# A change to a kernel

A Trainium2 kernel in raw Bass. Each change is traced through the code before it is run; then its result is given, and at the end why.

## The inputs

The reference program's inputs, by name, type and shape:

~~~text
L0_attn_x: float32 [2, 512, 512]
L0_attn_Wq: float32 [4096, 512]
L0_attn_Wk: float32 [1024, 512]
L0_attn_Wv: float32 [1024, 512]
L0_attn_Wo: float32 [512, 4096]
L0_attn_q_norm_w: float32 [128]
L0_attn_k_norm_w: float32 [128]
L0_ffn_gate_w: int32 [1376, 512]
L0_ffn_gate_s: float32 [1376]
L0_ffn_up_w: int32 [1376, 512]
L0_ffn_up_s: float32 [1376]
L0_ffn_down_w: int32 [512, 1376]
L0_ffn_down_s: float32 [512]
~~~

## The kernel

This version passes the check below. Parts that the changes do not touch are left out, as marked.

~~~python
import math
from contextlib import ExitStack
import concourse.bass as bass
from concourse import mybir
F32 = mybir.dt.float32
F32R = mybir.dt.float32r
I32 = mybir.dt.int32
ALU = mybir.AluOpType
ACT = mybir.ActivationFunctionType
AX_X = mybir.AxisListType.X
P = 128
BATCH, SEQ, DM = 2, 512, 512
TOK = BATCH * SEQ
HEADS, KV_HEADS, HD = 32, 8, 128
GROUP = HEADS // KV_HEADS
DFF = 1376
NT = TOK // P
TB = SEQ // P
NC = DM // P
QW = GROUP * HD
KVW = 2 * HD
TILES = KV_HEADS * NT
FULL = DFF // P
REST = DFF - FULL * P
NF = FULL + 1
RMS_EPS, LN_EPS = 1e-6, 1e-5
SCALE = HD / math.sqrt(HD)
SLOPE0 = 2 ** (-2 ** (-(math.log2(HEADS) - 3)))
SLOPES = [SLOPE0 * SLOPE0 ** i for i in range(GROUP)]
MASKED = 1e30 * 2 ** KV_HEADS
HUGE = 3.0e38
STEPS = KV_HEADS * BATCH * GROUP
SCAN = 3 * DFF * DM // (P * STEPS)
NARROW = 2.0 ** 12
WIDTH = [P * (i + 1) for i in range(TB)]
COL = [sum(WIDTH[:i]) for i in range(TB)]
SCORES = sum(WIDTH)
BANKS = [[0], [1, 3], [2]]
PT_COL = {0: 0, 1: SEQ, 3: SEQ + 384, 2: 2 * SEQ}
PT_WIDTH = {j: SEQ - P * j for j in range(TB)}
BANK_COL = [0, SEQ, 2 * SEQ]
BANK_WIDTH = [sum(PT_WIDTH[j] for j in bank) for bank in BANKS]
def block_kernel(nc, xT, x, wq, wkv, wo, q_norm, k_norm, gate_up, gate_up_rest, down, down_rest,
                 gate_s, gate_s_rest, up_s, up_s_rest, down_s, ffn_weights, out):
    ctx = ExitStack()
    with ctx:
        def sem(name):
            return ctx.enter_context(nc.semaphore(name))
        def tensor(stack, name, shape, dt=F32):
            return stack.enter_context(nc.sbuf_tensor(name, shape, dt))
        h = tensor(ctx, "h", [P, NT, DM])
        ident = tensor(ctx, "ident", [P, P])
# ... lines 53 to 80 left out
        oT_hi = tensor(attn, "oT_hi", [P, BATCH, GROUP, SEQ], F32R)
        oT_lo = tensor(attn, "oT_lo", [P, BATCH, GROUP, SEQ], F32R)
# ... lines 83 to 96 left out
        ffn = ExitStack()
# ... lines 98 to 101 left out
        down_scale = tensor(ffn, "down_scale", [P, DM])
# ... lines 103 to 106 left out
        hT_hi = tensor(ffn, "hT_hi", [P, NC, TOK], F32R)
        hT_lo = tensor(ffn, "hT_lo", [P, NC, TOK], F32R)
        act_hi = tensor(ffn, "act_hi", [P, NF, SEQ], F32R)
        act_lo = tensor(ffn, "act_lo", [P, NF, SEQ], F32R)
        down_raw = [tensor(ffn, f"down_raw{s}", [P, DM], I32) for s in range(2)]
        down_f = [tensor(ffn, f"down_f{s}", [P, DM]) for s in range(2)]
        down_hi = tensor(ffn, "down_hi", [P, NF, DM], F32R)
        down_lo = tensor(ffn, "down_lo", [P, NF, DM], F32R)
        silu = [tensor(ffn, f"silu{s}", [P, SEQ]) for s in range(2)]
        gated = [tensor(ffn, f"gated{s}", [P, SEQ]) for s in range(2)]
        y = [tensor(ffn, f"y{n}", [P, DM]) for n in range(TB)]
        ffn.close()
        bank = [ctx.enter_context(nc.psum_tensor(f"bank{i}", [P, 512], F32)) for i in range(8)]
        score_bank = bank[0:2]
        q_bank, kv_bank, o_bank, wo_bank = bank[2], bank[3], bank[6], bank[7]
        tr_bank = bank[4:6]
        x_in, kv_in, q_in, wo_in, norm_in = (sem(f"{n}_in") for n in ("x", "kv", "q", "wo", "norm"))
        xT_in = [sem(f"xT_in{b}") for b in range(BATCH)]
        rest_in, scales_in, y_out = (sem(n) for n in ("rest_in", "scales_in", "y_out"))
        gu_in, down_in = [sem(f"gu_in{s}") for s in range(2)], [sem(f"down_in{s}") for s in range(2)]
        consts_made = sem("consts_made")
        apart = sem("apart")
        consts, bias_ready, k_scale_ready = sem("consts"), sem("bias_ready"), sem("k_scale_ready")
# ... lines 130 to 140 left out
        o_done, oT_hi_ready, oT_ready = sem("o_done"), sem("oT_hi_ready"), sem("oT_ready")
        wo_done, added = sem("wo_done"), sem("added")
        stats_ready, var_ready, var_eps_ready, ln_rstd_ready, ln_done = (
            sem(n) for n in ("stats_ready", "var_ready", "var_eps_ready", "ln_rstd_ready", "ln_done"))
        hT_done, hT_hi_ready, hT_ready = sem("hT_done"), sem("hT_hi_ready"), sem("hT_ready")
        scan_in, scanned, row_max_ready, row_max_done, weight_max_ready, narrow_ready = (
            sem(n) for n in ("scan_in", "scanned", "row_max_ready", "row_max_done", "weight_max_ready", "narrow_ready"))
        gu_hi_ready, gu_ready, rest_hi_ready, rest_ready = (
            sem(n) for n in ("gu_hi_ready", "gu_ready", "rest_hi_ready", "rest_ready"))
        down_f_ready, down_hi_ready, down_ready = sem("down_f_ready"), sem("down_hi_ready"), sem("down_ready")
        gate_done, up_done, silu_ready, gated_ready = sem("gate_done"), sem("up_done"), sem("silu_ready"), sem("gated_ready")
        act_hi_ready, act_ready = sem("act_hi_ready"), sem("act_ready")
        y_done, y_scaled, y_added, y_ready = sem("y_done"), sem("y_scaled"), sem("y_added"), sem("y_ready")
        def wait(engine, semaphore, value):
            if not isinstance(value, int) or value > 0:
                engine.wait_ge(semaphore, value)
        def wait_apart(engine, semaphore, value):
            engine.wait_ge(semaphore, value)
            engine.sem_inc(apart, 1)
        def f32(ap):
            return ap.bitcast(F32)
        block = ctx.enter_context(nc.Block())
        @block.sync
        def _(sp):
# ... lines 165 to 178 left out
            def load_scan(step):
                sp.wait_ge(scanned, step + 1)
                sp.dma_start(scan_raw[:], ffn_weights[bass.ds(step + 1, 1), :, :].rearrange("s p n -> (s p) n")).then_inc(scan_in, 16)
# ... lines 182 to 198 left out
            for n in range(4):
                load_scan(STEPS - 8 + n)
            sp.wait_ge(wow_ready, KV_HEADS)
            sp.wait_ge(q_done, TILES)
            sp.dma_start(gu_rest_raw[:].rearrange("p a c f -> p (a c f)"), gate_up_rest).then_inc(rest_in, 16)
            def load_pair(b, pair):
                for s in range(2):
                    wait(sp, gu_ready, FULL * b + 2 * pair + s - 1)
                    sp.dma_start(gu_raw[s][:].rearrange("p a c f -> p (a c f)"),
                                 gate_up[bass.ds(2 * pair + s, 1), :, :].rearrange("j p n -> (j p) n")).then_inc(gu_in[s], 16)
            def load_down(pair):
                for s in range(2):
                    wait(sp, down_f_ready, 2 * pair + s - 1)
                    sp.dma_start(down_raw[s][:], down[bass.ds(2 * pair + s, 1), :, :].rearrange("j p d -> (j p) d")).then_inc(down_in[s], 16)
            load_pair(0, 0)
            sp.dma_start(gate_scale[:, 0:FULL], gate_s).then_inc(scales_in, 16)
            sp.dma_start(gate_scale[0:REST, FULL:NF], gate_s_rest).then_inc(scales_in, 16)
            sp.dma_start(up_scale[:, 0:FULL], up_s).then_inc(scales_in, 16)
            sp.dma_start(up_scale[0:REST, FULL:NF], up_s_rest).then_inc(scales_in, 16)
            sp.dma_start(down_scale[:], down_s.partition_broadcast(P)).then_inc(scales_in, 16)
            for n in range(4, 7):
                load_scan(STEPS - 8 + n)
            sp.wait_ge(added, TILES)
            load_down(0)
            with sp.Fori(1, FULL // 2) as pair:
                load_pair(0, pair)
                load_down(pair)
            sp.wait_ge(down_f_ready, FULL - 1)
            sp.dma_start(down_raw[0][0:REST, :], down_rest).then_inc(down_in[0], 16)
            load_pair(1, 0)
            for n in range(TB):
                sp.wait_ge(y_ready, n + 1)
                sp.dma_start(out[n, :, :], y[n][:]).then_inc(y_out, 16)
            with sp.Fori(1, FULL // 2) as pair:
                load_pair(1, pair)
            for n in range(TB):
                sp.wait_ge(y_ready, TB + n + 1)
                sp.dma_start(out[TB + n, :, :], y[n][:]).then_inc(y_out, 16)
            sp.wait_ge(y_out, 16 * NT)
        LEAD = 5
        def has_tile(last, b, n):
            return not last or 4 * b + n + LEAD < NT
        def tile_row(b, n):
            return 1 - b if n < 3 else b
        @block.tensor
        def _(pe):
            def product(dst, a_hi, a_lo, b_hi, b_lo, first, last):
                nc.tensor.matmul(dst, a_hi, b_lo, start=first, stop=False)
                nc.tensor.matmul(dst, a_lo, b_hi, start=False, stop=False)
                return nc.tensor.matmul(dst, a_hi, b_hi, start=False, stop=last)
# ... lines 249 to 260 left out
            def transpose_qk(tile, k_bank):
                pe.wait_ge(normed, tile + 1)
                for i in range(GROUP):
                    last = nc.tensor.transpose(tr_bank[1][:, i * P:(i + 1) * P], qk[:, i, :], ident[:])
                last.then_inc(qT_done, 1)
                pe.wait_ge(v_ready, tile + 1)
                nc.tensor.transpose(k_bank[:, KVW:KVW + P], qk[:, GROUP, :], ident[:]).then_inc(kT_done, 1)
# ... lines 268 to 280 left out
                cols = slice(PT_COL[j], PT_COL[j] + PT_WIDTH[j])
                return product(o_bank[:, j * P:SEQ], v_hi[:, b, j, :], v_lo[:, b, j, :],
                               pT_hi[:, cols], pT_lo[:, cols], j == 0, j == 2)
            def project_out(tile, b, n, half):
                if half == 0:
                    wait(pe, added, tile)
                q = slice(n * P, (n + 1) * P)
                for i in (2 * half, 2 * half + 1):
                    last = product(wo_bank[:], oT_hi[:, b, i, q], oT_lo[:, b, i, q],
                                   wo_hi[:, i, :], wo_lo[:, i, :], i == 0, i == GROUP - 1)
                if half == 1:
                    last.then_inc(wo_done, 1)
            def group(g, first, last):
                for b in range(BATCH):
                    for n in range(GROUP):
# ... lines 296 to 333 left out
                        if has_prev:
                            if n == 0:
                                pe.wait_ge(oT_ready, 8 * g + 4 * b)
                                if b == 1:
                                    pe.wait_ge(wow_ready, g + 1)
                            project_out(k - 4, 1 - b, n, 0)
                        if has_next:
                            transpose_qk(k + LEAD, kv_bank)
                        if has_prev:
                            project_out(k - 4, 1 - b, n, 1)
            first_q = [q_bank, score_bank[0], score_bank[1], o_bank]
            first_kv = [kv_bank, wo_bank, tr_bank[0], kv_bank]
            pe.wait_ge(consts, 2)
# ... lines 347 to 373 left out
            group(KV_HEADS - 1, False, True)
            def transpose_h(t):
                pe.wait_ge(ln_done, t + 1)
                wait(pe, hT_ready, t - 1)
                for c in range(NC):
                    last = nc.tensor.transpose(tr_bank[t % 2][:, c * P:(c + 1) * P], h[:, t, c * P:(c + 1) * P], ident[:])
                last.then_inc(hT_done, 1)
            pe.wait_ge(oT_ready, 8 * KV_HEADS)
            for n in range(GROUP):
                project_out(TILES - 4 + n, 1, n, 0)
                project_out(TILES - 4 + n, 1, n, 1)
                transpose_h(n)
                if n == 0:
                    pe.wait_ge(row_max_ready, 1)
                    nc.tensor.transpose(score_bank[0][0:1, 0:P], row_max[:], ident[:]).then_inc(row_max_done, 1)
            def feed_forward(has_lo):
                def hidden(b, banks, weights_hi, weights_lo, rows):
                    tok = slice(SEQ * b, SEQ * (b + 1))
                    for a, done in ((0, gate_done), (1, up_done)):
                        dst = banks[a][0:rows, :]
                        for c in range(NC):
                            nc.tensor.matmul(dst, weights_hi[:, a, c, :], hT_lo[:, c, tok], start=c == 0, stop=False)
                            if has_lo:
                                nc.tensor.matmul(dst, weights_lo[:, a, c, :], hT_hi[:, c, tok], start=False, stop=False)
                            last = nc.tensor.matmul(dst, weights_hi[:, a, c, :], hT_hi[:, c, tok], start=False, stop=c == NC - 1)
                        last.then_inc(done, 1)
                def hidden_pair(b, pair):
                    for s in range(2):
                        pe.wait_ge(gu_ready, FULL * b + 2 * pair + s + 1)
                        wait(pe, gated_ready, NF * b + 2 * pair + s - 1)
                        hidden(b, (bank[s], bank[2 + s]), gu_hi[s], gu_lo[s], P)
                def down_tile(b, n):
                    dst = bank[6 + n % 2][:]
                    for j in range(NF):
# ... lines 408 to 412 left out
                        last = nc.tensor.matmul(dst, act_hi[0:rows, j, q], down_hi[0:rows, j, :], start=False, stop=j == NF - 1)
                    last.then_inc(y_done, 1)
                for b in range(BATCH):
                    pe.wait_ge(hT_ready, TB * b + TB)
                    hidden_pair(b, 0)
                    with pe.Fori(1, FULL // 2) as pair:
                        hidden_pair(b, pair)
                    pe.wait_ge(rest_ready, 1)
                    wait(pe, y_scaled, TB * b)
                    hidden(b, bank[6:8], gu_rest_hi, gu_rest_lo, REST)
                    if b == 0:
                        for n in range(TB):
                            transpose_h(TB + n)
                    pe.wait_ge(down_ready, NF)
                    pe.wait_ge(act_ready, NF * b + NF)
                    for n in range(TB):
                        if n >= 2:
                            pe.wait_ge(y_scaled, TB * b + n - 1)
                        down_tile(b, n)
            pe.wait_ge(narrow_ready, 1)
            is_narrow = pe.value_load(narrow[0:1, 0:1], min_val=0, max_val=1)
            with pe.If(is_narrow == 0):
# ... lines 435 to 438 left out
        def _(act):
            def hi(dst, src):
                return nc.scalar.activation(dst, src, ACT.Copy)
            def split_kv(g):
# ... lines 443 to 472 left out
            def split_pT(k, which):
                act.wait_ge(pT_done, 3 * k + which + 1)
                hi(pT_hi[:, BANK_COL[which]:BANK_COL[which] + BANK_WIDTH[which]],
                   tr_bank[which % 2][:, 0:BANK_WIDTH[which]]).then_inc(pT_hi_ready, 1)
            def group(g, first, last):
                for b in range(BATCH):
                    for n in range(GROUP):
                        k = 8 * g + 4 * b + n
                        has_next = has_tile(last, b, n)
                        has_scores = not (last and b == 1 and n == GROUP - 1)
                        wait(act, o_done, k)
                        split_pT(k, 0)
                        split_pT(k, 1)
                        if has_next:
                            tile_squares(k + LEAD, q_bank, kv_bank)
                        split_pT(k, 2)
                        if has_next and n < 3:
                            tile_v(tile_row(b, n), (n + 1) % TB, kv_bank)
                        if has_scores:
                            for i in range(3):
                                exponentials(k + 1, i)
                        act.wait_ge(o_done, k + 1)
                        if has_next and n == 3:
                            tile_v(tile_row(b, n), (n + 1) % TB, kv_bank)
                        hi(oT_hi[:, b, n, :], o_bank[:]).then_inc(oT_hi_ready, 1)
                        if has_scores:
                            exponentials(k + 1, 3)
                        if b == 0 and n == 2 and not last:
                            split_kv(g + 1)
                        if has_next:
                            tile_qkT(k + LEAD, tile_row(b, n), (n + 1) % TB, kv_bank)
                        if b == 0 and n == 2 and not last:
                            split_q(g + 1)
                        if b == 0 and n == 3:
                            split_o(g)
# ... lines 508 to 532 left out
                group(g, False, False)
            group(KV_HEADS - 1, False, True)
            def split_gu(b, pair, s):
                j = 2 * pair + s
                act.wait_ge(gu_in[s], 16 * (FULL // 2 * b + pair + 1))
                wait(act, up_done, NF * b + j - 1)
                hi(gu_hi[s][:], gu_raw[s][:]).then_inc(gu_hi_ready, 1)
            def split_h(t):
                act.wait_ge(hT_done, t + 1)
                hi(hT_hi[:, :, t * P:(t + 1) * P], tr_bank[t % 2][:].rearrange("p (c q) -> p c q", c=NC)).then_inc(hT_hi_ready, 1)
            def hidden(b, j, s, gate_bank, rows):
                chunk = NF * b + j
                act.wait_ge(gate_done, chunk + 1)
                nc.scalar.activation(silu[s][0:rows, :], gate_bank[0:rows, :], ACT.Silu,
                                     scale=gate_scale[0:rows, bass.ds(j, 1)]).then_inc(silu_ready, 1)
                act.wait_ge(gated_ready, chunk + 1)
                hi(act_hi[0:rows, bass.ds(j, 1), :].rearrange("p j q -> p (j q)"), gated[s][0:rows, :]).then_inc(act_hi_ready, 1)
            def hidden_pair(b, pair):
                split_gu(b, pair, 1)
                hidden(b, 2 * pair, 0, bank[0], P)
                split_gu(b, pair + 1, 0)
                hidden(b, 2 * pair + 1, 1, bank[1], P)
            split_gu(0, 0, 0)
            act.wait_ge(rest_in, 16)
            hi(gu_rest_hi[:], gu_rest_raw[:]).then_inc(rest_hi_ready, 1)
            for t in range(TB):
                split_h(t)
            act.wait_ge(scales_in, 16 * 5)
            for b in range(BATCH):
                if b > 0:
                    split_gu(b, 0, 0)
                hidden_pair(b, 0)
                with act.Fori(1, FULL // 2 - 1) as pair:
                    hidden_pair(b, pair)
                split_gu(b, FULL // 2 - 1, 1)
                hidden(b, FULL - 2, 0, bank[0], P)
                hidden(b, FULL - 1, 1, bank[1], P)
                hidden(b, FULL, 0, bank[6], REST)
                if b == 0:
                    for n in range(TB):
                        split_h(TB + n)
        @block.vector
        def _(dve):
            def lo(dst, src, hi):
                return nc.vector.tensor_tensor(dst, src, f32(hi), ALU.subtract)
            def tile_squares(tile):
                dve.wait_ge(sq_ready, tile + 1)
                nc.vector.tensor_reduce(sq_sum[:], qk[:], AX_X, ALU.add).then_inc(sq_sum_ready, 1)
            def tile_norm(tile, b, n, from_q, from_kv):
                dve.wait_ge(rstd_ready, tile + 1)
# ... lines 583 to 600 left out
            def invert(k, half):
                dve.wait_ge(exp_done, 4 * k + 2 * half + 2)
                two = slice(2 * half, 2 * half + 2)
                nc.vector.reciprocal(row_inv[:, two], row_sum[:, two]).then_inc(inv_ready, 1)
            def norm_widest(k):
                dve.wait_ge(inv_ready, 2 * k + 2)
                cols = probs[:, COL[3]:COL[3] + WIDTH[3]]
                nc.vector.tensor_scalar(cols, cols, row_inv[:, 3:4], None, ALU.mult).then_inc(probs3_ready, 1)
            def split_q(g):
                dve.wait_ge(qw_hi_ready, g + 1)
                lo(wq_lo[:].rearrange("p c n -> p (c n)"), stage_q,
                   wq_hi[:].rearrange("p c n -> p (c n)")).then_inc(qw_ready, 1)
            def add_attention(tile, t):
                dve.wait_ge(wo_done, tile + 1)
                nc.vector.tensor_tensor(h[:, t, :], wo_bank[:], h[:, t, :], ALU.add).then_inc(added, 1)
            def split_pT(k, which):
                dve.wait_ge(pT_hi_ready, 3 * k + which + 1)
                cols = slice(BANK_COL[which], BANK_COL[which] + BANK_WIDTH[which])
                lo(pT_lo[:, cols], tr_bank[which % 2][:, 0:BANK_WIDTH[which]], pT_hi[:, cols]).then_inc(pT_ready, 1)
            def statistics(tile, s, src):
                nc.vector.bn_stats(ln_stats[:, s, :], src).then_inc(stats_ready, 1)
                dve.wait_ge(stats_ready, tile + 1)
                nc.vector.bn_aggr(ln_mean_var[:, s, :], ln_stats[:, s, :]).then_inc(var_ready, 1)
            def normalize(tile, s, dst, src):
                dve.wait_ge(ln_rstd_ready, tile + 1)
                return nc.vector.tensor_scalar(dst, src, ln_mean_var[:, s, 0:1], ln_rstd[:, s, :], ALU.subtract, ALU.mult)
# ... lines 627 to 629 left out
            def h_statistics(t):
                dve.wait_ge(added, TILES - NT + t + 1)
                statistics(t, t % 2, h[:, t, :])
            def h_normalize(t):
                normalize(t, t % 2, h[:, t, :], h[:, t, :]).then_inc(ln_done, 1)
# ... lines 635 to 707 left out
            with dve.Fori(1, KV_HEADS - 1) as g:
                group(g, False, False)
            group(KV_HEADS - 1, False, True)
            def split_gu(b, j, s):
                dve.wait_ge(gu_hi_ready, FULL * b + j + 1)
                lo(gu_lo[s][:].rearrange("p a c f -> p (a c f)"), gu_raw[s][:].rearrange("p a c f -> p (a c f)"),
                   gu_hi[s][:].rearrange("p a c f -> p (a c f)")).then_inc(gu_ready, 1)
            def split_h(t):
                dve.wait_ge(hT_hi_ready, t + 1)
                tok = slice(t * P, (t + 1) * P)
                lo(hT_lo[:, :, tok], tr_bank[t % 2][:].rearrange("p (c q) -> p c q", c=NC), hT_hi[:, :, tok]).then_inc(hT_ready, 1)
            def hidden(b, j, s, up_bank, rows):
                chunk = NF * b + j
                dve.wait_ge(silu_ready, chunk + 1)
                dve.wait_ge(up_done, chunk + 1)
                nc.vector.scalar_tensor_tensor(gated[s][0:rows, :], up_bank[0:rows, :], up_scale[0:rows, bass.ds(j, 1)],
                                               silu[s][0:rows, :], ALU.mult, ALU.mult).then_inc(gated_ready, 1)
                dve.wait_ge(act_hi_ready, chunk + 1)
                part = bass.ds(j, 1)
                lo(act_lo[0:rows, part, :].rearrange("p j q -> p (j q)"), gated[s][0:rows, :],
                   act_hi[0:rows, part, :].rearrange("p j q -> p (j q)")).then_inc(act_ready, 1)
            def hidden_pair(b, pair):
                split_gu(b, 2 * pair + 1, 1)
                hidden(b, 2 * pair, 0, bank[2], P)
                split_gu(b, 2 * pair + 2, 0)
                hidden(b, 2 * pair + 1, 1, bank[3], P)
            h_normalize(TB - 1)
            dve.wait_ge(scanned, STEPS)
            nc.vector.tensor_reduce(row_max[:], scan_max[:], AX_X, ALU.max).then_inc(row_max_ready, 1)
            dve.wait_ge(row_max_done, 1)
            nc.vector.tensor_reduce(weight_max[:], score_bank[0][0:1, 0:P], AX_X, ALU.max).then_inc(weight_max_ready, 1)
            dve.wait_ge(weight_max_ready, 1)
            nc.vector.tensor_scalar(narrow[:], weight_max[:], NARROW, None, ALU.is_le).then_inc(narrow_ready, 1)
            split_gu(0, 0, 0)
            dve.wait_ge(rest_hi_ready, 1)
            lo(gu_rest_lo[:].rearrange("p a c f -> p (a c f)"), gu_rest_raw[:].rearrange("p a c f -> p (a c f)"),
               gu_rest_hi[:].rearrange("p a c f -> p (a c f)")).then_inc(rest_ready, 1)
            for n in range(GROUP):
                add_attention(TILES - 4 + n, TB + n)
                split_h(n)
            for n in range(TB):
                h_statistics(TB + n)
                if n > 0:
                    h_normalize(TB + n - 1)
            h_normalize(NT - 1)
            dve.wait_ge(scales_in, 16 * 5)
            for b in range(BATCH):
                if b > 0:
                    split_gu(b, 0, 0)
                hidden_pair(b, 0)
                with dve.Fori(1, FULL // 2 - 1) as pair:
                    hidden_pair(b, pair)
                split_gu(b, FULL - 1, 1)
                hidden(b, FULL - 2, 0, bank[2], P)
                hidden(b, FULL - 1, 1, bank[3], P)
                hidden(b, FULL, 0, bank[7], REST)
                if b == 0:
                    for n in range(TB):
                        split_h(TB + n)
                else:
                    dve.wait_ge(y_out, 16 * TB)
                for n in range(TB):
                    tile = TB * b + n
                    dve.wait_ge(y_done, tile + 1)
                    nc.vector.tensor_tensor(y[n][:], bank[6 + n % 2][:], down_scale[:], ALU.mult).then_inc(y_scaled, 1)
                    dve.wait_ge(y_scaled, tile + 1)
                    nc.vector.tensor_tensor(y[n][:], y[n][:], h[:, tile, :], ALU.add).then_inc(y_added, 1)
                    dve.wait_ge(y_added, tile + 1)
                    statistics(NT + tile, n % 2, y[n][:])
                    normalize(NT + tile, n % 2, y[n][:], y[n][:]).then_inc(y_ready, 1)
        @block.gpsimd
        def _(pool):
            nc.gpsimd.memset(minus_half[:], -0.5).then_inc(consts, 1)
            nc.gpsimd.memset(rms_eps[:], RMS_EPS * HD).then_inc(consts_made, 1)
            nc.gpsimd.memset(ident[:], 1.0).then_inc(consts_made, 1)
            pool.wait_ge(consts_made, 2)
            nc.gpsimd.affine_select(ident[:], ident[:], pattern=[[-1, P]], compare_op=ALU.is_equal, fill=0.0,
                                    base=0, channel_multiplier=1).then_inc(consts, 1)
            def lo(dst, src, hi):
                return nc.gpsimd.tensor_tensor(dst, src, f32(hi), ALU.subtract)
            def split_kv(g):
# ... lines 789 to 808 left out
            def layer_rstd(tile, s):
                wait_apart(pool, var_ready, tile + 1)
                nc.gpsimd.tensor_scalar(ln_var_eps[:, s, :], ln_mean_var[:, s, 1:2], 1.0, LN_EPS, ALU.mult, ALU.add).then_inc(var_eps_ready, 1)
                pool.wait_ge(var_eps_ready, tile + 1)
                nc.gpsimd.tensor_tensor(ln_rstd[:, s, :], ln_var_eps[:, s, :], minus_half[:, 0:1], ALU.pow).then_inc(ln_rstd_ready, 1)
            def group(g, last):
                for b in range(BATCH):
                    for n in range(GROUP):
                        k = 8 * g + 4 * b + n
                        has_scores = not (last and b == 1 and n == GROUP - 1)
                        if has_tile(last, b, n):
                            tile_rstd(k + LEAD)
                        if has_scores:
                            norm_probs(k + 1, 0)
                            norm_probs(k + 1, 1)
                            norm_probs(k + 1, 2)
                        if b == 1 and not last:
                            wait_apart(pool, biased, 4 * k + 4)
                            nc.gpsimd.tensor_scalar(neg_bias[:, n, :], neg_bias[:, n, :], 0.5, 0.0, ALU.mult, ALU.add).then_inc(bias_ready, 1)
                        if b == 0 and n == 2 and not last:
                            split_kv(g + 1)
                        if b == 0 and n == 3:
                            split_o(g)
                        if last and b == 1:
                            layer_rstd(n, n % 2)
            split_kv(0)
            split_q(0)
            for i in range(GROUP):
# ... lines 837 to 840 left out
                nc.gpsimd.tensor_scalar(bias, bias, SLOPES[i], None, ALU.mult).then_inc(consts_made, 1)
                pool.wait_ge(consts_made, 2 * i + 4)
                nc.gpsimd.affine_select(bias, bias, pattern=[[-1, SEQ]], compare_op=ALU.is_ge, fill=MASKED,
                                        base=SEQ - P, channel_multiplier=1).then_inc(bias_ready, 1)
# ... lines 845 to 848 left out
            group(0, False)
            with pool.Fori(1, KV_HEADS - 1) as g:
                group(g, False)
            def split_down(pair, s, rows):
                j = 2 * pair + s
                wait_apart(pool, down_in[s], 16 * (pair + 1))
                part = bass.ds(j, 1)
                hi_part = down_hi[0:rows, part, :].rearrange("p j d -> p (j d)")
                lo_part = down_lo[0:rows, part, :].rearrange("p j d -> p (j d)")
                nc.gpsimd.tensor_copy(down_f[s][0:rows, :], down_raw[s][0:rows, :]).then_inc(down_f_ready, 1)
                wait_apart(pool, down_f_ready, j + 1)
                nc.gpsimd.tensor_copy(hi_part, down_f[s][0:rows, :]).then_inc(down_hi_ready, 1)
                pool.wait_ge(down_hi_ready, j + 1)
                lo(lo_part, down_f[s][0:rows, :], hi_part).then_inc(down_ready, 1)
            group(KV_HEADS - 1, True)
            for t in range(TB, NT):
                layer_rstd(t, t % 2)
            with pool.Fori(0, FULL // 2) as pair:
                for s in range(2):
                    split_down(pair, s, P)
            split_down(FULL // 2, 0, REST)
            with pool.Fori(0, NT // 2) as pair:
                for s in range(2):
                    layer_rstd(NT + 2 * pair + s, s)
def kernel(L0_attn_x, L0_attn_Wq, L0_attn_Wk, L0_attn_Wv, L0_attn_Wo, L0_attn_q_norm_w, L0_attn_k_norm_w,
# ... lines 874 to 881 left out
        both = np.stack([gate, up]).reshape(2, -1, min(P, gate.shape[0]), NC, P)
# ... lines 883 to 887 left out
    gate, up, down = (np.asarray(a) for a in (L0_ffn_gate_w, L0_ffn_up_w, L0_ffn_down_w))
# ... lines 889 to 910 left out
    ins = [nc.dram_tensor(name, a.shape, mybir.dt.from_np(a.dtype), kind="ExternalInput").ap() for name, a in arrays.items()]
    out = nc.dram_tensor("out", (NT, P, DM), F32, kind="ExternalOutput").ap()
# ... lines 913 to 916 left out
~~~

## The check

Each version is built for the chip and then run in the instruction-level simulator with its race detector on. The run must end, and the outputs must be finite and agree with the reference within bounds. A version can fail by a data race, a semaphore race, a deadlock, NaN or inf, wrong values, a read of memory that it has not written, or a refusal by the build. The simulator fills memory that was never written with NaN and refuses most reads of bytes that still belong to an earlier tile. The race detector takes semaphore waits and drains, with what follows from them, as order. Queue order serves between TensorE's matmuls and transposes, except in the row-tile case below; on another engine it does not order a compute instruction's write after an earlier compute instruction's read, whatever the distance. It also counts as data races, when nothing orders them, two engines on one PSUM bank and 32-partition quadrant, reads included; two matmuls from different row tiles of one tiling mode into one bank and quadrant; and two Pool instructions in which different Q7 cores both read or both write the same 16 partitions, the cores being counted from each operand's start partition. A wait on an engine's compute instruction covers its earlier compute instructions. Most reads of SBUF or PSUM bytes last written under another tensor's name are refused, padding included.

## Change 1, to the kernel above

~~~diff
--- before.py
+++ after.py
@@ -108,22 +108,24 @@
         hT_lo = tensor(ffn, "hT_lo", [P, NC, TOK], F32R)
         act_hi = tensor(ffn, "act_hi", [P, NF, SEQ], F32R)
         act_lo = tensor(ffn, "act_lo", [P, NF, SEQ], F32R)
-        down_raw = [tensor(ffn, f"down_raw{s}", [P, DM], I32) for s in range(2)]
-        down_f = [tensor(ffn, f"down_f{s}", [P, DM]) for s in range(2)]
+        down_raw = tensor(ffn, "down_raw", [P, NF, DM], I32)
         down_hi = tensor(ffn, "down_hi", [P, NF, DM], F32R)
         down_lo = tensor(ffn, "down_lo", [P, NF, DM], F32R)
         silu = [tensor(ffn, f"silu{s}", [P, SEQ]) for s in range(2)]
         gated = [tensor(ffn, f"gated{s}", [P, SEQ]) for s in range(2)]
-        y = [tensor(ffn, f"y{n}", [P, DM]) for n in range(TB)]
+        y = [down_raw[:, n, :].bitcast(F32) for n in range(TB)]
         ffn.close()
         bank = [ctx.enter_context(nc.psum_tensor(f"bank{i}", [P, 512], F32)) for i in range(8)]
         score_bank = bank[0:2]
         q_bank, kv_bank, o_bank, wo_bank = bank[2], bank[3], bank[6], bank[7]
         tr_bank = bank[4:6]
+        tail_bank = [wo_bank, o_bank]
+        h_bank = [bank[i] for i in (4, 5, 1, 3, 4, 5, 6, 7)]
         x_in, kv_in, q_in, wo_in, norm_in = (sem(f"{n}_in") for n in ("x", "kv", "q", "wo", "norm"))
         xT_in = [sem(f"xT_in{b}") for b in range(BATCH)]
         rest_in, scales_in, y_out = (sem(n) for n in ("rest_in", "scales_in", "y_out"))
-        gu_in, down_in = [sem(f"gu_in{s}") for s in range(2)], [sem(f"down_in{s}") for s in range(2)]
+        gu_in = [sem(f"gu_in{s}") for s in range(2)]
+        down_in = [sem(f"down_in{pair}") for pair in range(FULL // 2 + 1)]
         consts_made = sem("consts_made")
         apart = sem("apart")
         consts, bias_ready, k_scale_ready = sem("consts"), sem("bias_ready"), sem("k_scale_ready")
@@ -147,7 +149,7 @@
             sem(n) for n in ("scan_in", "scanned", "row_max_ready", "row_max_done", "weight_max_ready", "narrow_ready"))
         gu_hi_ready, gu_ready, rest_hi_ready, rest_ready = (
             sem(n) for n in ("gu_hi_ready", "gu_ready", "rest_hi_ready", "rest_ready"))
-        down_f_ready, down_hi_ready, down_ready = sem("down_f_ready"), sem("down_hi_ready"), sem("down_ready")
+        down_hi_ready, down_ready = sem("down_hi_ready"), sem("down_ready")
         gate_done, up_done, silu_ready, gated_ready = sem("gate_done"), sem("up_done"), sem("silu_ready"), sem("gated_ready")
         act_hi_ready, act_ready = sem("act_hi_ready"), sem("act_ready")
         y_done, y_scaled, y_added, y_ready = sem("y_done"), sem("y_scaled"), sem("y_added"), sem("y_ready")
@@ -206,10 +208,6 @@
                     wait(sp, gu_ready, FULL * b + 2 * pair + s - 1)
                     sp.dma_start(gu_raw[s][:].rearrange("p a c f -> p (a c f)"),
                                  gate_up[bass.ds(2 * pair + s, 1), :, :].rearrange("j p n -> (j p) n")).then_inc(gu_in[s], 16)
-            def load_down(pair):
-                for s in range(2):
-                    wait(sp, down_f_ready, 2 * pair + s - 1)
-                    sp.dma_start(down_raw[s][:], down[bass.ds(2 * pair + s, 1), :, :].rearrange("j p d -> (j p) d")).then_inc(down_in[s], 16)
             load_pair(0, 0)
             sp.dma_start(gate_scale[:, 0:FULL], gate_s).then_inc(scales_in, 16)
             sp.dma_start(gate_scale[0:REST, FULL:NF], gate_s_rest).then_inc(scales_in, 16)
@@ -219,21 +217,18 @@
             for n in range(4, 7):
                 load_scan(STEPS - 8 + n)
             sp.wait_ge(added, TILES)
-            load_down(0)
-            with sp.Fori(1, FULL // 2) as pair:
-                load_pair(0, pair)
-                load_down(pair)
-            sp.wait_ge(down_f_ready, FULL - 1)
-            sp.dma_start(down_raw[0][0:REST, :], down_rest).then_inc(down_in[0], 16)
+            for pair in range(1, FULL // 2 + 1):
+                if pair < FULL // 2:
+                    load_pair(0, pair)
+                sp.dma_start(down_raw[:, 2 * pair - 2:2 * pair, :],
+                             down[2 * pair - 2:2 * pair, :, :].rearrange("j p d -> p j d")).then_inc(down_in[pair - 1], 16)
+            sp.dma_start(down_raw[0:REST, FULL, :], down_rest).then_inc(down_in[FULL // 2], 16)
             load_pair(1, 0)
-            for n in range(TB):
-                sp.wait_ge(y_ready, n + 1)
-                sp.dma_start(out[n, :, :], y[n][:]).then_inc(y_out, 16)
             with sp.Fori(1, FULL // 2) as pair:
                 load_pair(1, pair)
-            for n in range(TB):
-                sp.wait_ge(y_ready, TB + n + 1)
-                sp.dma_start(out[TB + n, :, :], y[n][:]).then_inc(y_out, 16)
+            for t in range(NT):
+                sp.wait_ge(y_ready, t + 1)
+                sp.dma_start(out[t, :, :], y[t % TB]).then_inc(y_out, 16)
             sp.wait_ge(y_out, 16 * NT)
         LEAD = 5
         def has_tile(last, b, n):
@@ -281,12 +276,10 @@
                 cols = slice(PT_COL[j], PT_COL[j] + PT_WIDTH[j])
                 return product(o_bank[:, j * P:SEQ], v_hi[:, b, j, :], v_lo[:, b, j, :],
                                pT_hi[:, cols], pT_lo[:, cols], j == 0, j == 2)
-            def project_out(tile, b, n, half):
-                if half == 0:
-                    wait(pe, added, tile)
+            def project_out(b, n, half, dst):
                 q = slice(n * P, (n + 1) * P)
                 for i in (2 * half, 2 * half + 1):
-                    last = product(wo_bank[:], oT_hi[:, b, i, q], oT_lo[:, b, i, q],
+                    last = product(dst[:], oT_hi[:, b, i, q], oT_lo[:, b, i, q],
                                    wo_hi[:, i, :], wo_lo[:, i, :], i == 0, i == GROUP - 1)
                 if half == 1:
                     last.then_inc(wo_done, 1)
@@ -336,11 +329,12 @@
                                 pe.wait_ge(oT_ready, 8 * g + 4 * b)
                                 if b == 1:
                                     pe.wait_ge(wow_ready, g + 1)
-                            project_out(k - 4, 1 - b, n, 0)
+                            wait(pe, added, k - 4)
+                            project_out(1 - b, n, 0, wo_bank)
                         if has_next:
                             transpose_qk(k + LEAD, kv_bank)
                         if has_prev:
-                            project_out(k - 4, 1 - b, n, 1)
+                            project_out(1 - b, n, 1, wo_bank)
             first_q = [q_bank, score_bank[0], score_bank[1], o_bank]
             first_kv = [kv_bank, wo_bank, tr_bank[0], kv_bank]
             pe.wait_ge(consts, 2)
@@ -374,18 +368,21 @@
             group(KV_HEADS - 1, False, True)
             def transpose_h(t):
                 pe.wait_ge(ln_done, t + 1)
-                wait(pe, hT_ready, t - 1)
                 for c in range(NC):
-                    last = nc.tensor.transpose(tr_bank[t % 2][:, c * P:(c + 1) * P], h[:, t, c * P:(c + 1) * P], ident[:])
+                    last = nc.tensor.transpose(h_bank[t][:, c * P:(c + 1) * P], h[:, t, c * P:(c + 1) * P], ident[:])
                 last.then_inc(hT_done, 1)
-            pe.wait_ge(oT_ready, 8 * KV_HEADS)
+            pe.wait_ge(oT_ready, STEPS)
             for n in range(GROUP):
-                project_out(TILES - 4 + n, 1, n, 0)
-                project_out(TILES - 4 + n, 1, n, 1)
-                transpose_h(n)
+                pe.wait_ge(added, TILES - 4 if n == 0 else TILES - 4 + n - 1)
+                project_out(1, n, 0, tail_bank[n % 2])
+                project_out(1, n, 1, tail_bank[n % 2])
                 if n == 0:
+                    for t in range(TB - 1):
+                        transpose_h(t)
                     pe.wait_ge(row_max_ready, 1)
                     nc.tensor.transpose(score_bank[0][0:1, 0:P], row_max[:], ident[:]).then_inc(row_max_done, 1)
+                if n == 1:
+                    transpose_h(TB - 1)
             def feed_forward(has_lo):
                 def hidden(b, banks, weights_hi, weights_lo, rows):
                     tok = slice(SEQ * b, SEQ * (b + 1))
@@ -415,19 +412,25 @@
                 for b in range(BATCH):
                     pe.wait_ge(hT_ready, TB * b + TB)
                     hidden_pair(b, 0)
+                    if b == 0:
+                        pe.wait_ge(added, TILES)
+                        for t in range(TB, NT):
+                            transpose_h(t)
                     with pe.Fori(1, FULL // 2) as pair:
                         hidden_pair(b, pair)
                     pe.wait_ge(rest_ready, 1)
-                    wait(pe, y_scaled, TB * b)
+                    if b == 0:
+                        pe.wait_ge(hT_ready, NT)
+                    else:
+                        pe.wait_ge(y_scaled, TB)
                     hidden(b, bank[6:8], gu_rest_hi, gu_rest_lo, REST)
-                    if b == 0:
-                        for n in range(TB):
-                            transpose_h(TB + n)
-                    pe.wait_ge(down_ready, NF)
-                    pe.wait_ge(act_ready, NF * b + NF)
                     for n in range(TB):
-                        if n >= 2:
+                        if n < 2:
+                            pe.wait_ge(act_ready, NF * b + NF)
+                        else:
                             pe.wait_ge(y_scaled, TB * b + n - 1)
+                        if b == 0 and n == 0:
+                            pe.wait_ge(down_ready, FULL // 2 + 1)
                         down_tile(b, n)
             pe.wait_ge(narrow_ready, 1)
             is_narrow = pe.value_load(narrow[0:1, 0:1], min_val=0, max_val=1)
@@ -533,44 +536,55 @@
                 group(g, False, False)
             group(KV_HEADS - 1, False, True)
             def split_gu(b, pair, s):
-                j = 2 * pair + s
                 act.wait_ge(gu_in[s], 16 * (FULL // 2 * b + pair + 1))
-                wait(act, up_done, NF * b + j - 1)
+                if b == 0:
+                    wait(act, up_done, 2 * pair + s - 1)
+                else:
+                    act.wait_ge(up_done, FULL + s - 1 if isinstance(pair, int) and pair == 0 else NF + 2 * pair + s - 1)
                 hi(gu_hi[s][:], gu_raw[s][:]).then_inc(gu_hi_ready, 1)
+            def split_down(pair, rows, chunks):
+                act.wait_ge(down_in[pair], 16)
+                part = slice(2 * pair, 2 * pair + chunks)
+                hi(down_hi[0:rows, part, :], down_raw[0:rows, part, :]).then_inc(down_hi_ready, 1)
             def split_h(t):
                 act.wait_ge(hT_done, t + 1)
-                hi(hT_hi[:, :, t * P:(t + 1) * P], tr_bank[t % 2][:].rearrange("p (c q) -> p c q", c=NC)).then_inc(hT_hi_ready, 1)
-            def hidden(b, j, s, gate_bank, rows):
-                chunk = NF * b + j
-                act.wait_ge(gate_done, chunk + 1)
+                hi(hT_hi[:, :, t * P:(t + 1) * P], h_bank[t][:].rearrange("p (c q) -> p c q", c=NC)).then_inc(hT_hi_ready, 1)
+            def gate(b, j, s, gate_bank, rows):
+                act.wait_ge(gate_done, NF * b + j + 1)
                 nc.scalar.activation(silu[s][0:rows, :], gate_bank[0:rows, :], ACT.Silu,
                                      scale=gate_scale[0:rows, bass.ds(j, 1)]).then_inc(silu_ready, 1)
-                act.wait_ge(gated_ready, chunk + 1)
+            def split_act(b, j, s, rows):
+                act.wait_ge(gated_ready, NF * b + j + 1)
                 hi(act_hi[0:rows, bass.ds(j, 1), :].rearrange("p j q -> p (j q)"), gated[s][0:rows, :]).then_inc(act_hi_ready, 1)
-            def hidden_pair(b, pair):
-                split_gu(b, pair, 1)
-                hidden(b, 2 * pair, 0, bank[0], P)
-                split_gu(b, pair + 1, 0)
-                hidden(b, 2 * pair + 1, 1, bank[1], P)
-            split_gu(0, 0, 0)
+            def hidden_pair(b, pair, next_pair):
+                for s in range(2):
+                    gate(b, 2 * pair + s, s, bank[s], P)
+                    if next_pair is not None:
+                        split_gu(*next_pair, s)
+                    split_act(b, 2 * pair + s, s, P)
+            for s in range(2):
+                split_gu(0, 0, s)
             act.wait_ge(rest_in, 16)
             hi(gu_rest_hi[:], gu_rest_raw[:]).then_inc(rest_hi_ready, 1)
             for t in range(TB):
                 split_h(t)
             act.wait_ge(scales_in, 16 * 5)
-            for b in range(BATCH):
-                if b > 0:
-                    split_gu(b, 0, 0)
-                hidden_pair(b, 0)
-                with act.Fori(1, FULL // 2 - 1) as pair:
-                    hidden_pair(b, pair)
-                split_gu(b, FULL // 2 - 1, 1)
-                hidden(b, FULL - 2, 0, bank[0], P)
-                hidden(b, FULL - 1, 1, bank[1], P)
-                hidden(b, FULL, 0, bank[6], REST)
-                if b == 0:
-                    for n in range(TB):
-                        split_h(TB + n)
+            for pair in range(FULL // 2):
+                hidden_pair(0, pair, (0, pair + 1) if pair < FULL // 2 - 1 else (1, 0))
+                if pair == 0:
+                    for t in range(TB, NT):
+                        split_h(t)
+                else:
+                    split_down(pair - 1, P, 2)
+            split_down(FULL // 2 - 1, P, 2)
+            split_down(FULL // 2, REST, 1)
+            gate(0, FULL, 0, bank[6], REST)
+            split_act(0, FULL, 0, REST)
+            with act.Fori(0, FULL // 2 - 1) as pair:
+                hidden_pair(1, pair, (1, pair + 1))
+            hidden_pair(1, FULL // 2 - 1, None)
+            gate(1, FULL, 0, bank[6], REST)
+            split_act(1, FULL, 0, REST)
         @block.vector
         def _(dve):
             def lo(dst, src, hi):
@@ -708,73 +722,91 @@
             with dve.Fori(1, KV_HEADS - 1) as g:
                 group(g, False, False)
             group(KV_HEADS - 1, False, True)
-            def split_gu(b, j, s):
-                dve.wait_ge(gu_hi_ready, FULL * b + j + 1)
+            def split_gu(b, pair, s):
+                dve.wait_ge(gu_hi_ready, FULL * b + 2 * pair + s + 1)
                 lo(gu_lo[s][:].rearrange("p a c f -> p (a c f)"), gu_raw[s][:].rearrange("p a c f -> p (a c f)"),
                    gu_hi[s][:].rearrange("p a c f -> p (a c f)")).then_inc(gu_ready, 1)
             def split_h(t):
                 dve.wait_ge(hT_hi_ready, t + 1)
                 tok = slice(t * P, (t + 1) * P)
-                lo(hT_lo[:, :, tok], tr_bank[t % 2][:].rearrange("p (c q) -> p c q", c=NC), hT_hi[:, :, tok]).then_inc(hT_ready, 1)
-            def hidden(b, j, s, up_bank, rows):
-                chunk = NF * b + j
-                dve.wait_ge(silu_ready, chunk + 1)
-                dve.wait_ge(up_done, chunk + 1)
+                lo(hT_lo[:, :, tok], h_bank[t][:].rearrange("p (c q) -> p c q", c=NC), hT_hi[:, :, tok]).then_inc(hT_ready, 1)
+            def split_down(pair, rows, chunks):
+                dve.wait_ge(down_hi_ready, pair + 1)
+                lo(*(a[0:rows, bass.ds(2 * pair, chunks), :].rearrange("p j d -> p (j d)")
+                     for a in (down_lo, down_raw, down_hi))).then_inc(down_ready, 1)
+            def gate(b, j, s, up_bank, rows):
+                dve.wait_ge(silu_ready, NF * b + j + 1)
+                dve.wait_ge(up_done, NF * b + j + 1)
                 nc.vector.scalar_tensor_tensor(gated[s][0:rows, :], up_bank[0:rows, :], up_scale[0:rows, bass.ds(j, 1)],
                                                silu[s][0:rows, :], ALU.mult, ALU.mult).then_inc(gated_ready, 1)
-                dve.wait_ge(act_hi_ready, chunk + 1)
+            def split_act(b, j, s, rows):
+                dve.wait_ge(act_hi_ready, NF * b + j + 1)
                 part = bass.ds(j, 1)
                 lo(act_lo[0:rows, part, :].rearrange("p j q -> p (j q)"), gated[s][0:rows, :],
                    act_hi[0:rows, part, :].rearrange("p j q -> p (j q)")).then_inc(act_ready, 1)
-            def hidden_pair(b, pair):
-                split_gu(b, 2 * pair + 1, 1)
-                hidden(b, 2 * pair, 0, bank[2], P)
-                split_gu(b, 2 * pair + 2, 0)
-                hidden(b, 2 * pair + 1, 1, bank[3], P)
+            def hidden_pair(b, pair, next_pair):
+                for s in range(2):
+                    gate(b, 2 * pair + s, s, bank[2 + s], P)
+                    if next_pair is not None:
+                        split_gu(*next_pair, s)
+                    split_act(b, 2 * pair + s, s, P)
+            def output(b):
+                if b > 0:
+                    dve.wait_ge(y_out, 16 * TB)
+                for n in range(TB):
+                    tile = TB * b + n
+                    dve.wait_ge(y_done, tile + 1)
+                    nc.vector.tensor_tensor(y[n], bank[6 + n % 2][:], down_scale[:], ALU.mult).then_inc(y_scaled, 1)
+                    dve.wait_ge(y_scaled, tile + 1)
+                    nc.vector.tensor_tensor(y[n], y[n], h[:, tile, :], ALU.add).then_inc(y_added, 1)
+                    dve.wait_ge(y_added, tile + 1)
+                    statistics(NT + tile, n % 2, y[n])
+                    normalize(NT + tile, n % 2, y[n], y[n]).then_inc(y_ready, 1)
             h_normalize(TB - 1)
             dve.wait_ge(scanned, STEPS)
             nc.vector.tensor_reduce(row_max[:], scan_max[:], AX_X, ALU.max).then_inc(row_max_ready, 1)
+            for s in range(2):
+                split_gu(0, 0, s)
+            add_attention(TILES - 4, TB)
+            h_statistics(TB)
+            for t in range(TB - 1):
+                split_h(t)
             dve.wait_ge(row_max_done, 1)
             nc.vector.tensor_reduce(weight_max[:], score_bank[0][0:1, 0:P], AX_X, ALU.max).then_inc(weight_max_ready, 1)
             dve.wait_ge(weight_max_ready, 1)
             nc.vector.tensor_scalar(narrow[:], weight_max[:], NARROW, None, ALU.is_le).then_inc(narrow_ready, 1)
-            split_gu(0, 0, 0)
+            add_attention(TILES - 3, TB + 1)
+            h_statistics(TB + 1)
+            h_normalize(TB)
+            split_h(TB - 1)
+            for n in range(2, GROUP):
+                add_attention(TILES - 4 + n, TB + n)
+                h_statistics(TB + n)
+                h_normalize(TB + n - 1)
             dve.wait_ge(rest_hi_ready, 1)
             lo(gu_rest_lo[:].rearrange("p a c f -> p (a c f)"), gu_rest_raw[:].rearrange("p a c f -> p (a c f)"),
                gu_rest_hi[:].rearrange("p a c f -> p (a c f)")).then_inc(rest_ready, 1)
-            for n in range(GROUP):
-                add_attention(TILES - 4 + n, TB + n)
-                split_h(n)
-            for n in range(TB):
-                h_statistics(TB + n)
-                if n > 0:
-                    h_normalize(TB + n - 1)
             h_normalize(NT - 1)
             dve.wait_ge(scales_in, 16 * 5)
-            for b in range(BATCH):
-                if b > 0:
-                    split_gu(b, 0, 0)
-                hidden_pair(b, 0)
-                with dve.Fori(1, FULL // 2 - 1) as pair:
-                    hidden_pair(b, pair)
-                split_gu(b, FULL - 1, 1)
-                hidden(b, FULL - 2, 0, bank[2], P)
-                hidden(b, FULL - 1, 1, bank[3], P)
-                hidden(b, FULL, 0, bank[7], REST)
-                if b == 0:
-                    for n in range(TB):
-                        split_h(TB + n)
-                else:
-                    dve.wait_ge(y_out, 16 * TB)
-                for n in range(TB):
-                    tile = TB * b + n
-                    dve.wait_ge(y_done, tile + 1)
-                    nc.vector.tensor_tensor(y[n][:], bank[6 + n % 2][:], down_scale[:], ALU.mult).then_inc(y_scaled, 1)
-                    dve.wait_ge(y_scaled, tile + 1)
-                    nc.vector.tensor_tensor(y[n][:], y[n][:], h[:, tile, :], ALU.add).then_inc(y_added, 1)
-                    dve.wait_ge(y_added, tile + 1)
-                    statistics(NT + tile, n % 2, y[n][:])
-                    normalize(NT + tile, n % 2, y[n][:], y[n][:]).then_inc(y_ready, 1)
+            hidden_pair(0, 0, (0, 1))
+            for t in range(TB, NT):
+                split_h(t)
+            with dve.Fori(1, FULL // 2 - 1) as pair:
+                hidden_pair(0, pair, (0, pair + 1))
+                split_down(pair - 1, P, 2)
+            hidden_pair(0, FULL // 2 - 1, (1, 0))
+            for pair in range(FULL // 2 - 2, FULL // 2):
+                split_down(pair, P, 2)
+            split_down(FULL // 2, REST, 1)
+            gate(0, FULL, 0, bank[7], REST)
+            split_act(0, FULL, 0, REST)
+            output(0)
+            with dve.Fori(0, FULL // 2 - 1) as pair:
+                hidden_pair(1, pair, (1, pair + 1))
+            hidden_pair(1, FULL // 2 - 1, None)
+            gate(1, FULL, 0, bank[7], REST)
+            split_act(1, FULL, 0, REST)
+            output(1)
         @block.gpsimd
         def _(pool):
             nc.gpsimd.memset(minus_half[:], -0.5).then_inc(consts, 1)
@@ -849,24 +881,9 @@
             group(0, False)
             with pool.Fori(1, KV_HEADS - 1) as g:
                 group(g, False)
-            def split_down(pair, s, rows):
-                j = 2 * pair + s
-                wait_apart(pool, down_in[s], 16 * (pair + 1))
-                part = bass.ds(j, 1)
-                hi_part = down_hi[0:rows, part, :].rearrange("p j d -> p (j d)")
-                lo_part = down_lo[0:rows, part, :].rearrange("p j d -> p (j d)")
-                nc.gpsimd.tensor_copy(down_f[s][0:rows, :], down_raw[s][0:rows, :]).then_inc(down_f_ready, 1)
-                wait_apart(pool, down_f_ready, j + 1)
-                nc.gpsimd.tensor_copy(hi_part, down_f[s][0:rows, :]).then_inc(down_hi_ready, 1)
-                pool.wait_ge(down_hi_ready, j + 1)
-                lo(lo_part, down_f[s][0:rows, :], hi_part).then_inc(down_ready, 1)
             group(KV_HEADS - 1, True)
             for t in range(TB, NT):
                 layer_rstd(t, t % 2)
-            with pool.Fori(0, FULL // 2) as pair:
-                for s in range(2):
-                    split_down(pair, s, P)
-            split_down(FULL // 2, 0, REST)
             with pool.Fori(0, NT // 2) as pair:
                 for s in range(2):
                     layer_rstd(NT + 2 * pair + s, s)
~~~

### Trace

1. The diff, hunk by hunk.
- Tensors: `down_raw` becomes one I32 [P, 11, 512] tensor (FULL = 10, REST = 96, NF = 11). `down_f` goes. `y[n]` becomes a bitcast of `down_raw[:, n, :]`.
- Names: `tail_bank = [wo_bank, o_bank]` is banks 7 and 6. `h_bank` is banks 4, 5, 1, 3, 4, 5, 6, 7. `down_in` becomes six semaphores, and `down_f_ready` goes.
- SP: the down loads go in pairs, unthrottled, after `added` reaches TILES = 64. All eight stores of `y` move to the end.
- PE `project_out`: takes `dst`, and its wait on `added` moves to the callers.
- PE tail: `project_out` goes to `tail_bank[n % 2]`, and `transpose_h` to `h_bank[t]`, with `hT_ready` no longer awaited there.
- PE feed-forward: transposes 4 to 7 move after `hidden_pair(0, 0)`, with new waits before banks 6 and 7.
- ACT: `split_gu`, `gate` and `split_act` are reordered, and `split_down` is added.
- DVE: the same reordering, with `output(b)`; the tail is interleaved anew.
- Pool: `split_down` is removed.

2. Tensors and space. The removed tensors hold 4 + 4 + 8 = 16 KiB per partition and the new one 22 KiB, so growth is 6 KiB. The sizes on lines 53 to 80, 83 to 96 and 98 to 106 are partly left out, so no total can be formed.

3. Does a `y` write hit `down_raw` chunks 0 to 3 before they have been read? `output(0)` waits `y_done`. PE starts the first `down_tile` after `pe.wait_ge(down_ready, FULL // 2 + 1)`, which is 6, the count of DVE's six `split_down` calls. Each of those waits for ACT's `down_hi_ready`. All readers are ordered before the write. The bytes keep the name `down_raw`, so no foreign-name read arises.

4. Down loads. `down_raw[:, 2 * pair - 2:2 * pair, :]` for pair 1 fills chunks 0 and 1 and raises `down_in[0]`; for pair 5 it fills 8 and 9 and raises `down_in[4]`. The rest fills 96 rows of chunk 10 and raises `down_in[5]`. Each semaphore serves one DMA, and ACT waits for 16. As the Trainium skill's page on DMA says, the full 16 means that the data has landed.

5. Stores. SP issues stores 0 to 3 after all b = 1 weight loads. Does `output(1)` wait for something SP cannot reach? `load_pair(1, pair)` needs only `gu_ready`, which DVE raises inside `hidden_pair(1, ...)` before `output(1)`. SP then reaches the stores, and `dve.wait_ge(y_out, 16 * TB)` is met by the first four. No cycle there.

6. PE tail, banks on the write side. `pe.wait_ge(oT_ready, STEPS)` is 64, the old `8 * KV_HEADS`.
- n = 0: waits `added` >= 60, writes bank 7 with tile 60.
- n = 1: waits `added` >= 60, writes bank 6 with tile 61.
- n = 2: waits `added` >= 61, writes bank 7 with tile 62.
- n = 3: waits `added` >= 62, writes bank 6 with tile 63.
These counts suit a reader that alternates banks with PE: bank 7 is free once tile 60 is added, and bank 6 once tile 61 is. Does the reader alternate?

7. The reader is DVE's `add_attention(tile, t)`. Its printed body is `dve.wait_ge(wo_done, tile + 1)` followed by `nc.vector.tensor_tensor(h[:, t, :], wo_bank[:], h[:, t, :], ALU.add).then_inc(added, 1)`. No hunk covers it: the DVE hunks begin around the helper `lo` only as context, and then at `split_gu`. The new tail calls are `add_attention(TILES - 4, TB)`, `add_attention(TILES - 3, TB + 1)` and the loop over n = 2, 3, none with a bank argument. So DVE reads `wo_bank`, bank 7, for all four tiles.

8. Tile 61 in detail. PE at n = 1 finishes tile 61 in bank 6 and raises `wo_done` to 62. DVE then reads bank 7, which still held tile 60 at that moment. PE's next waits are `ln_done` >= 4 in `transpose_h(TB - 1)` and then `added` >= 61. Could either order PE behind DVE's read for tile 61? `ln_done` = 4 comes from `h_normalize(TB - 1)`, before all of the tail adds in DVE's program. `added` = 61 comes from `add_attention(TILES - 4, TB)`, the add before this one. Neither comes after the read. In the other direction, DVE's read waits only for `wo_done` >= 62, which precedes PE's writes of tile 62.

So the read of bank 7 for tile 61 and PE's n = 2 matmuls into bank 7 are unordered, on the same quadrants and the same bytes. The Trainium skill's page on PSUM has such a pair of TensorE write and VectorE read on one bank × quadrant as a collision, with no arbitration. The missing order holds on every schedule, since the detector goes by waits.

9. Values too. Row block TB + 1 of `h` receives tile 60's projection, or part of tile 62's, in place of tile 61's. Block TB + 3 receives whatever bank 7 holds in place of tile 63. Bank 6 is never added. The data is finite, so this would appear later as wrong outputs.

10. `h_bank` for t = 0 to 3. Banks 4 and 5 were last read by `split_pT`. DVE waits for ACT's `oT_hi_ready` before finishing the split of oT, per the names; the line itself is left out. A wait on `oT_ready` then covers earlier instructions of both engines. Banks 1 and 3 carry scores and kv of earlier tiles, and their readers are likewise earlier.

11. `h_bank` for t = 4 to 7, after `pe.wait_ge(added, TILES)`. Banks 4 and 5 were read by `split_h(0)` and `split_h(1)`, and `hT_ready` >= 4 was awaited before `hidden_pair(0, 0)`. The gate rest into banks 6 and 7 waits `hT_ready` >= 8. In order.

12. Statistics slots. `h_statistics(TB + 1)` rewrites slot 1, last read by `h_normalize(3)` on the same queue, which alone gives no order. It waits `added` >= 64 - 8 + 5 + 1 = 62, raised by the add just before it and after that normalize. `h_statistics(6)` waits 63, raised after `h_normalize(4)`. Ordered.

13. Weight slots. `split_gu(1, 0, s)` on ACT waits `up_done` >= FULL + s - 1 = 9 + s, so chunk 8 + s has used slot s. For b = 1, pair 1, s = 0, the wait is 11 + 2 - 1 = 12, chunk 0 of batch 1. Right. ACT gets past the `gu_in[0]` wait in `split_gu(0, 1, 0)` only after SP's `added` >= 64, which DVE raises without needing it, so no cycle.

14. Earlier writes of `gu_hi[1]` and `gu_lo[1]`. They now run while PE still reads oT. Whether they share bytes with an attention tensor depends on left-out allocations, and the verdict does not rest on it.

15. Weighing. The deadlock paths followed close. The decisive fault is steps 7 and 8: the writer alternates between banks 7 and 6 while `add_attention` keeps reading bank 7, and PE's relaxed wait of 61 no longer protects that read. The race is met in the tail, before any output can be compared; the wrong values of step 9 come later. The forecast is a data race on PSUM bank 7.

Verdict before the run: it fails with a data race (chance of passing: 3 in 100).

### Result

The version failed with a data race.

~~~text
PsumBankConflict: PSUM bank conflict (core 0): DVE READ(bank7) and the earlier PE WRITE(bank7) both use PSUM bank 7, partitions 0-31, and nothing orders them: the earlier instruction is PE instruction #4802 and engine DVE is only synchronized with PE instructions through #4789.
Prior Instruction I-2684 :  PE Matmult out=[dt.float32@bank7_set:[[512, 128], [1, 512]]] in=[dt.float32r@wo_hi_set+1024:[[2048, 128], [1, 512]], dt.float32r@oT_hi_set+3328:[[4096, 128], [1, 128]]] start_tensor_calc=False stop_tensor_calc=False tile_size=(128, 128) tile_position=(0, 0) 
Current Instruction I-6137 : DVE TensorTensor wait:S[wo_done]>=62 out=[dt.float32@h_set+2560:[[4096, 128], [1, 512]]] in=[dt.float32@bank7_set:[[512, 128], [1, 512]], dt.float32@h_set+2560:[[4096, 128], [1, 512]]] op=AluOpType.add  update:S[added]++1
~~~

## Trying a fix

Steps 7 and 8 found it. Offset `h_set+2560` is block 5, with `wo_done` >= 62: tile 61's add. `oT_hi_set+3328` is b 1, i 2, n 2: tile 62's matmul, PE #4802. DVE needs the writer's bank; a default keeps `wo_bank` for the group calls.

~~~diff
--- before.py
+++ after.py
@@ -625,7 +625,7 @@
                 lo(wq_lo[:].rearrange("p c n -> p (c n)"), stage_q,
                    wq_hi[:].rearrange("p c n -> p (c n)")).then_inc(qw_ready, 1)
-            def add_attention(tile, t):
+            def add_attention(tile, t, src=wo_bank):
                 dve.wait_ge(wo_done, tile + 1)
-                nc.vector.tensor_tensor(h[:, t, :], wo_bank[:], h[:, t, :], ALU.add).then_inc(added, 1)
+                nc.vector.tensor_tensor(h[:, t, :], src[:], h[:, t, :], ALU.add).then_inc(added, 1)
             def split_pT(k, which):
                 dve.wait_ge(pT_hi_ready, 3 * k + which + 1)
@@ -768,5 +768,5 @@
             for s in range(2):
                 split_gu(0, 0, s)
-            add_attention(TILES - 4, TB)
+            add_attention(TILES - 4, TB, tail_bank[0])
             h_statistics(TB)
             for t in range(TB - 1):
@@ -776,10 +776,10 @@
             dve.wait_ge(weight_max_ready, 1)
             nc.vector.tensor_scalar(narrow[:], weight_max[:], NARROW, None, ALU.is_le).then_inc(narrow_ready, 1)
-            add_attention(TILES - 3, TB + 1)
+            add_attention(TILES - 3, TB + 1, tail_bank[1])
             h_statistics(TB + 1)
             h_normalize(TB)
             split_h(TB - 1)
             for n in range(2, GROUP):
-                add_attention(TILES - 4 + n, TB + n)
+                add_attention(TILES - 4 + n, TB + n, tail_bank[n % 2])
                 h_statistics(TB + n)
                 h_normalize(TB + n - 1)
~~~

Tiles 60 to 63 are now read from banks 7, 6, 7, 6, as written, and the waits on `added` for 61 and 62 cover the reads before each bank is reused. No count or space changes. The remaining risk is a second fault so far hidden: the early writes of `gu_hi[1]` and `gu_lo[1]`, whose placement over attention tensors is left out, or a later feed-forward order. The printed waits there recount well, so passing is likely. Chance of passing: 82 in 100.

The patched version passed the check.

The pass confirms the argument `src` and the banks 7, 6, 7, 6, with the waits of 61 and 62 kept; no run tested one hunk alone, and the patched version was not run on a chip. This cures the fault: each add reads the bank its product was written to, with no wait added and no overlap given up. The cause's "for the group calls" rests on left-out lines. The printed lines show no further place to mend.

## Why change 1 failed

The deciding rule, in the check's text and on the Trainium skill's page on PSUM, is that a TensorE write and a VectorE read on one bank and quadrant must be ordered. Before the change, `wait(pe, added, tile)` made PE wait, before each product into the single bank, until the previous tile had been added; for tile 62 that was a count of 62.

A chip would be harmed (not run): that page has such a collision raise an error and corrupt reads, and bank 6 would never be added.

The trace in hindsight. The verdict and its forecast were right. Steps 7 and 8 decided it, finding the unchanged `wo_bank` read and the very pair in the message.

Step 8's "which still held tile 60 at that moment" is false for the run: the message gives tile 62's matmul as the earlier instruction on bank 7. Step 9 already allowed for part of tile 62. Step 5 places every `gu_ready` count for `load_pair(1, pair)` inside `hidden_pair(1, ...)`; those for pair 1, 11 and 12, come from `hidden_pair(0, FULL // 2 - 1, (1, 0))`, still before `output(1)`, so its conclusion holds.

Step 9's wrong values were never compared in a run; the patched version reads bank 6 for tiles 61 and 63, so it lacks that fault. Step 10 rested on names and a left-out line, step 14 on left-out allocations. The failing version was built and ran as far as the add for tile 61, so the space in step 2 sufficed; the patched version keeps the parts of steps 10 and 14, and its pass settles them for the check.

To carry over. When a change spreads a producer over two PSUM banks and lowers its wait to suit, check that each consumer reads the same bank for the same tile, including helpers that the diff leaves untouched.
